# Phi scale taken across partitions by the tensor engine, the last output tiles finished on the vector engine, and loads and splits issued in a new order

A Trainium2 kernel in raw Bass, reviewed for correctness before it was run.

## The reference

~~~python
import numpy as np
import jax
import jax.numpy as jnp
def _softmax(x, axis=-1):
    return jax.nn.softmax(x, axis=axis)
def _gelu(x):
    return jax.nn.gelu(x, approximate=True)
def _silu(x):
    return jax.nn.silu(x)
def _sigmoid(x):
    return jax.nn.sigmoid(x)
def _layernorm(x, axis=-1, eps=1e-05):
    m = jnp.mean(x, axis=axis, keepdims=True)
    v = jnp.var(x, axis=axis, keepdims=True)
    return (x - m) / jnp.sqrt(v + eps)
def _scatter_add(tgt, idx, src, axis=0):
    return tgt.at[idx].add(src)
def _segment_sum(src, seg, n):
    return jax.ops.segment_sum(src, seg, n)
kernel_name = 'mk_sandwich_d1_jaxref_r4_2db92d'
def setup_inputs(seed: int=0):
    np.random.seed(seed)
    _w = jnp.asarray
    def _L0_attn_setup():
        import jax, jax.numpy as jnp
        import numpy as np
        DIM = 256
        EPS = 1e-05
        def _layernorm(x, w, b):
            mu = jnp.mean(x, axis=-1, keepdims=True)
            var = jnp.mean(jnp.square(x - mu), axis=-1, keepdims=True)
            return (x - mu) * jax.lax.rsqrt(var + EPS) * w + b
        key = jax.random.key(seed)
        ks = jax.random.split(key, 7)
        C = DIM
        x = jax.random.normal(ks[0], (4, 1024, C), dtype=jnp.float32)
        norm_w = jnp.ones((C,), dtype=jnp.float32)
        norm_b = jnp.zeros((C,), dtype=jnp.float32)
        s = 1.0 / np.sqrt(C)
        qkv_w = jax.random.uniform(ks[1], (3 * C, C), dtype=jnp.float32, minval=-s, maxval=s)
        qkv_b = jax.random.uniform(ks[2], (3 * C,), dtype=jnp.float32, minval=-s, maxval=s)
        proj_w = jax.random.uniform(ks[3], (C, C), dtype=jnp.float32, minval=-s, maxval=s)
        proj_b = jax.random.uniform(ks[4], (C,), dtype=jnp.float32, minval=-s, maxval=s)
        return {'x': x, 'norm_w': norm_w, 'norm_b': norm_b, 'qkv_w': qkv_w, 'qkv_b': qkv_b, 'proj_w': proj_w, 'proj_b': proj_b}
    _L0_attn_in = _L0_attn_setup()
    def _L0_ffn_setup():
        import jax, jax.numpy as jnp
        import numpy as np
        B, M, D = (4, 512, 256)
        N, P = (64, 32)
        key = jax.random.key(seed)
        k1, k2, k3, k4 = jax.random.split(key, 4)
        x = jax.random.normal(k1, (B, M, D), dtype=jnp.float32)
        phi = jax.random.normal(k2, (D, N, P), dtype=jnp.float32) * (1.0 / np.sqrt(D))
        W = jax.random.normal(k3, (N, D, D), dtype=jnp.float32) * (1.0 / np.sqrt(D))
        b = jax.random.normal(k4, (N, D), dtype=jnp.float32) * 0.01
        return {'x': x, 'phi': phi, 'W': W, 'b': b}
    _L0_ffn_in = _L0_ffn_setup()
    _d = {'L0_attn_x': _L0_attn_in['x'], 'L0_attn_norm_w': _L0_attn_in['norm_w'], 'L0_attn_norm_b': _L0_attn_in['norm_b'], 'L0_attn_qkv_w': _L0_attn_in['qkv_w'], 'L0_attn_qkv_b': _L0_attn_in['qkv_b'], 'L0_attn_proj_w': _L0_attn_in['proj_w'], 'L0_attn_proj_b': _L0_attn_in['proj_b'], 'L0_ffn_phi': _L0_ffn_in['phi'], 'L0_ffn_W': _L0_ffn_in['W'], 'L0_ffn_b': _L0_ffn_in['b']}
    _x0 = _d['L0_attn_x']
    _d['L0_attn_x'] = jax.random.normal(jax.random.fold_in(jax.random.key(seed), 1), (2, 2048, 256), dtype=_x0.dtype)
    del _x0
    return _d
def reference(L0_attn_x, L0_attn_norm_w, L0_attn_norm_b, L0_attn_qkv_w, L0_attn_qkv_b, L0_attn_proj_w, L0_attn_proj_b, L0_ffn_phi, L0_ffn_W, L0_ffn_b):
    def _L0_attn_ref(x, norm_w, norm_b, qkv_w, qkv_b, proj_w, proj_b):
        import jax, jax.numpy as jnp
        import numpy as np
        DIM = 256
        EPS = 1e-05
        def _layernorm(x, w, b):
            mu = jnp.mean(x, axis=-1, keepdims=True)
            var = jnp.mean(jnp.square(x - mu), axis=-1, keepdims=True)
            return (x - mu) * jax.lax.rsqrt(var + EPS) * w + b
        B, T, C = x.shape
        residual = x
        h = _layernorm(x, norm_w, norm_b)
        qkv = jnp.einsum('btc,oc->bto', h, qkv_w) + qkv_b
        q, k, v = (qkv[..., :C], qkv[..., C:2 * C], qkv[..., 2 * C:])
        attn = jnp.einsum('btc,bsc->bts', q, k) / jnp.sqrt(jnp.float32(C))
        o = jnp.einsum('bts,bsc->btc', attn, v)
        o = jnp.einsum('btc,oc->bto', o, proj_w) + proj_b
        return residual + o
    def _L0_ffn_ref(x, phi, W, b):
        import jax, jax.numpy as jnp
        import numpy as np
        B, M, D = (4, 512, 256)
        N, P = (64, 32)
        logits = jnp.einsum('bmd,dnp->bmnp', x, phi)
        dispatch = jax.nn.softmax(logits, axis=0)
        bsz, m, n, p = logits.shape
        combine = jax.nn.softmax(logits.reshape(bsz, m, n * p), axis=-1).reshape(bsz, m, n, p)
        slots = jnp.einsum('bmd,bmnp->bnpd', x, dispatch)
        y = jnp.einsum('bnpd,nde->bnpe', slots, W) + b[None, :, None, :]
        out = jnp.einsum('bnpd,bmnp->bmd', y, combine)
        return out
    x = L0_attn_x
    x = x + _layernorm(_L0_attn_ref(_layernorm(x, axis=-1), L0_attn_norm_w, L0_attn_norm_b, L0_attn_qkv_w, L0_attn_qkv_b, L0_attn_proj_w, L0_attn_proj_b), axis=-1)
    x = x + _layernorm(_L0_ffn_ref(_layernorm(x, axis=-1), L0_ffn_phi, L0_ffn_W, L0_ffn_b), axis=-1)
    return x
_drawn_inputs = setup_inputs
def setup_inputs(seed=0):
    import zlib
    import numpy as np
    out = dict(_drawn_inputs(seed))
    spreads = {'L0_attn_norm_w': (1.0, 0.2), 'L0_attn_norm_b': (0.0, 0.1)}
    factors = {'L0_attn_proj_b': 8.0, 'L0_ffn_b': 8.0}
    for name, (base, spread) in spreads.items():
        noise = np.random.default_rng([zlib.crc32(name.encode()), seed]).standard_normal(out[name].shape)
        drawn = base * np.exp(spread * noise) if base else spread * noise
        out[name] = jnp.asarray(drawn.astype(out[name].dtype))
    for name, factor in factors.items():
        out[name] = (out[name] * factor).astype(out[name].dtype)
    return out
~~~

## The kernel before

This version passed the check below.

Parts that the change does not touch are left out, as marked.

~~~python
import math
from contextlib import ExitStack
import concourse.bass as bass
from concourse import mybir
F32 = mybir.dt.float32
F16 = mybir.dt.float16
I32 = mybir.dt.int32
ALU = mybir.AluOpType
ACT = mybir.ActivationFunctionType
AX_X = mybir.AxisListType.X
AX_XY = mybir.AxisListType.XY
P = 128
EPS = 1e-5
X_SCALE = 2.0 ** 10
S_SCALE = 2.0 ** 12
E_LOG = 14 * math.log(2.0)
TOP_EXP = 13
class Arena:
    def __init__(self, tensor, words):
        self.tensor, self.words, self.at = tensor, words, 0
    def take(self, words, dtype=F32, rows=P):
        assert self.at + words <= self.words, (self.at, words, self.words)
# ... lines 23 to 25 left out
PASSED = []
# ... lines 27 to 47 left out
def build(nc, x, norm_w, norm_b, qkv_w, qkv_b, proj_wT, proj_b, phi, ffn_w, ffn_bT, out):
    B, T, C = x.shape
    N, D, _ = ffn_w.shape
    NP = phi.shape[1] * phi.shape[2]
    Q = phi.shape[2]
    NJ = T // P
    K = C // P
    KS = 3 * K
    NB = NP // 512
    NT = NP // P
    TB = 512 // P
    EP = P // Q
    GJ = 4
    XG = B * NJ // GJ
    NG = NJ // GJ
# ... lines 63 to 67 left out
    b_dram = nc.dram_tensor("expert_bias", [N, Q, D], F32, kind="Internal").ap()
    b_v = b_dram.rearrange("(t n) q e -> t (n q) e", n=EP)
    d_dram = nc.dram_tensor("logit_difference", [NJ, P, NP], F32, kind="Internal").ap()
    with ExitStack() as ctx:
        def sb(name, shape, dt=F32):
            return ctx.enter_context(nc.sbuf_tensor(name, shape, dt))
        def sem(name):
            return ctx.enter_context(nc.semaphore(name))
# ... lines 76 to 110 left out
        wbc = a.take(C)
        bbc = a.take(C)
        a.at = NJ * C
        wpT = a.take(K * C).rearrange("p (k c) -> p k c", k=K)
        G = a.take(K * C).rearrange("p (k c) -> p k c", k=K)
        U = a.take(K * C).rearrange("p (k c) -> p k c", k=K)
        S_sb = a.take(B * K * C).rearrange("p (b k c) -> p b k c", b=B, k=K)
        R = a.take(B * K * C).rearrange("p (b k c) -> p b k c", b=B, k=K)
        pb_row = a.take(C, rows=1)
        a = Arena(r_1, 6144)
        phf = a.take(K * NP).rearrange("p (k n) -> p k n", k=K)
        junk = a.take(KS * C).rearrange("p (s c) -> p s c", s=KS)
        a = Arena(r_2, 6656)
        Wt = a.take(4096).rearrange("p (w n k e) -> p w n k e", w=2, n=EP, k=K)
        xd = a.take(GJ * C).rearrange("p (j c) -> p j c", j=GJ)
        xdn = a.take(GJ * C, F16).rearrange("p (j h c) -> p j h c", j=GJ, h=2)
        a = Arena(r_1, 6144)
        tF = a.take(1024).rearrange("p (w n) -> p w n", w=2)
        thl = a.take(1024, F16).rearrange("p (w h n) -> p w h n", w=2, h=2)
# ... lines 130 to 181 left out
        psL = ctx.enter_context(nc.psum_tensor("psL", [P, 2048], F32))
        psM = ctx.enter_context(nc.psum_tensor("psM", [P, 2048], F32))
# ... lines 184 to 210 left out
        d_done, t_ready, d_copied, s_split, slots_used = (
            sem("d_done"), sem("t_ready"), sem("d_copied"), sem("s_split"), sem("slots_used"))
        d_stored = [sem(f"d_stored{i}") for i in range(2)]
        slots_evac, slots_evac_act = sem("slots_evac"), sem("slots_evac_act")
        yp_done, y_out, ymx_ready = sem("yp_done"), sem("y_out"), sem("ymx_ready")
        brow_done, brow_ready, b_stored = sem("brow_done"), sem("brow_ready"), sem("b_stored")
        b_loaded = [sem(f"b_loaded{i}") for i in range(2)]
        W2_loaded, W3_loaded, b23_loaded = sem("W2_loaded"), sem("W3_loaded"), sem("b23_loaded")
        ysum_ready, scale_ready, all_scales = sem("ysum_ready"), sem("scale_ready"), sem("all_scales")
        phi_scale, scales_ready = sem("phi_scale"), sem("scales_ready")
        yh_ready, yl_ready = sem("yh_ready"), sem("yl_ready")
        l_done, m1_ready, m0_ready, E1_ready, E0_ready = (
            sem("l_done"), sem("m1_ready"), sem("m0_ready"), sem("E1_ready"), sem("E0_ready"))
        eh_ready, el_ready = [sem(f"eh_ready{b}") for b in range(B)], [sem(f"el_ready{b}") for b in range(B)]
        eTh_loaded, eTl_loaded = [sem(f"eTh_loaded{b}") for b in range(B)], [sem(f"eTl_loaded{b}") for b in range(B)]
        comb_done = sem("comb_done")
        u_copied, u_ready, fin_ready = sem("u_copied"), sem("u_ready"), sem("fin_ready")
        dB_loaded = sem("dB_loaded")
        out_stored = [sem(f"out_stored{i}") for i in range(2)]
        y_lots = [(b, 2 * g + h) for g in range(2) for b in (1, 0) for h in range(2)]
        N_PAR = 5
        X_GROUPS = [(0, 0, 2), (0, 2, 2)] + [(b, j, GJ) for b in range(B) for j in range(0, NJ, GJ) if b + j]
        GROUP_OF = {(b, j + i): g for g, (b, j, n) in enumerate(X_GROUPS) for i in range(n)}
        Y_ORDER = [(0, 0), (0, 1), (0, 2), (0, 3), (1, 0), (1, 1), (1, 2), (0, 4), (1, 3), (0, 5), (1, 4), (0, 6), (1, 5), (0, 7), (1, 6), (1, 7)]
        X_ORDER = [(0, 0), (1, 0), (0, 1), (1, 1), (0, 2), (1, 2), (0, 3), (1, 3), (0, 4), (1, 4), (0, 5), (1, 5), (0, 6), (1, 6), (0, 7), (1, 7)]
        Y_AT = {q: i for i, q in enumerate(Y_ORDER)}
        X_AT = {q: i for i, q in enumerate(X_ORDER)}
# ... lines 238 to 240 left out
        H_BANKS = [bk[0], bk[1], psL_[0], psL_[1], bk[2], bk[3], bk[0], bk[1],
                   psL_[2], psL_[3], psL_[0], psL_[1], bk[2], bk[3], bk[2], bk[3]]
        H_AFTER = [0, 0, 0, 0, 0, 0, 2, 4, 0, 0, 6, 8, 10, 12, 26, 28]
        block = ctx.enter_context(nc.Block())
        @block.sync
        def _(sp):
            def load_x(g):
                b, j, n = X_GROUPS[g]
                sp.dma_start(xres[:, b, j:j + n, :], x_v[:, b, j:j + n, :]).then_inc(x_loaded[g], 16)
            for g in range(NG + 1):
                load_x(g)
# ... lines 252 to 265 left out
            def turn_x1(g):
                sp.wait_ge(x3l_ready, max(X_AT[1, 2 * g], X_AT[1, 2 * g + 1]) + 1)
                sp.dma_start_transpose(xx16[:, 0, g * GJ:g * GJ + GJ].rearrange("p j (g t) -> p (j g) t", t=P),
                                       x3n[:, 1, g * GJ:g * GJ + GJ].rearrange("p j h c -> p (j h c)")).then_inc(xT1_loaded, 16)
            def store_d(nb, j):
                sp.wait_ge(d_copied, nb * NJ + (j + 3))
                sp.dma_start(d_dram[j, :, bass.ds(nb * 512, 512)], dS[:, j % 2, :]).then_inc(d_stored[j % 2], 16)
            turn_xd(0); turn_xd(1); store_d(0, 0); store_d(0, 1); turn_xd(2); store_d(0, 2)
            store_d(0, 3); turn_xd(3); store_d(0, 4); store_d(0, 5); turn_x1(0); turn_xd(4)
# ... lines 275 to 278 left out
            for w in range(2):
                sp.dma_start(by[:, w], b_v[w]).then_inc(b_loaded[w], 16)
            sp.wait_ge(xhalf_done, 1)
            sp.dma_start(Wx, w_v[NT - 2]).then_inc(W2_loaded, 16)
            for w in range(2):
                sp.dma_start(byx[:, w], b_v[NT - 2 + w]).then_inc(b23_loaded, 16)
            def block_io(nb):
                for j in range(NJ):
                    store_d(nb, j)
                    if j % 4 == 3:
                        q = j // 4
                        sp.wait_ge(yp_done, (nb - 1) * TB + (q + 1))
                        sp.dma_start(Wt[:, q % 2], w_v[bass.ds((nb - 1) * TB + (q + 2), 1)].rearrange(
                            "t p n k e -> p (t n) k e")).then_inc(W_loaded[q % 2], 16)
                        sp.wait_ge(y_out, (nb - 1) * TB + (q + 3))
                        sp.dma_start(by[:, q % 2], b_v[bass.ds((nb - 1) * TB + (q + 2), 1)].rearrange(
                            "t p e -> p (t e)")).then_inc(b_loaded[q % 2], 16)
            with sp.Fori(1, NB) as nb:
                block_io(nb)
            sp.wait_ge(d_done, NB * NJ)
            sp.dma_start(dB, d_dram[0]).then_inc(dB_loaded, 16)
            sp.dma_start(Wz, w_v[NT - 1]).then_inc(W3_loaded, 16)
            def store(b, j, fin):
                wait_apart(sp, fin_ready, fin + 2)
                w = 1 - b
                sp.dma_start(out_v[:, b, bass.ds(j, 1), :].rearrange("p j c -> p (j c)"),
                             fo[:, w, :]).then_inc(out_stored[w], 16)
            def turn_E(b, j):
                wait_apart(sp, eh_ready[b], 2 * j + 2)
# ... lines 308 to 322 left out
            for i in range(2):
                sp.wait_ge(out_stored[i], 16 * (NJ + 1))
        @block.gpsimd
        def _(pool):
            own = Count(pool, pool_own)
            pool.sem_inc(fin_ready, 2)
            own.add(nc.gpsimd.memset(ident[:, :], 0.0))
            own.add(nc.gpsimd.memset(epst[:, 0:2], -0.5))
            own.add(nc.gpsimd.memset(epst[:, 2:3], -1.0))
            own.add(nc.gpsimd.memset(pb_sel[:, 0:P - 1], 0.0))
            own.add(nc.gpsimd.memset(pb_sel[:, P - 1:P], math.sqrt(C)))
            own.add(nc.gpsimd.memset(ones16[:, :], 1.0))
            own.add(nc.gpsimd.memset(half_mean, 0.5 / (Q * X_SCALE)))
            own.wait()
            nc.gpsimd.affine_select(out=ident[:, :], in_=ident[:, :], compare_op=ALU.not_equal, fill=1.0,
                                    base=0, pattern=[[-1, P]], channel_multiplier=1).then_inc(pool_const, 1)
            def rsqrt(o, v):
                n = v.shape[1]
                return nc.gpsimd.tensor_tensor(o, v, epst[:, 0:1].broadcast_to([P, n]), ALU.pow)
            def x_terms(g):
                b, j, n = X_GROUPS[g]
                tn = slice(j, j + n)
                e2, nm = ve[:, g % 2 * 8:g % 2 * 8 + n], ve[:, g % 2 * 8 + GJ:g % 2 * 8 + GJ + n]
                pool.wait_ge(stats_x, g + 1)
                if g >= 2:
                    pool.wait_ge(n1_ready, g - 1)
                own.add(nc.gpsimd.tensor_scalar(e2, mvx[:, b, tn, 1], 1.0 + EPS, EPS * EPS, ALU.mult, ALU.add))
                own.wait()
# ... lines 351 to 354 left out
            def residual_terms(b):
                e1, nm = ve[:, 16:32], ve[:, 32:48]
                if b:
                    pool.wait_ge(r0_ready, b)
                own.add(nc.gpsimd.tensor_scalar(e1, mvx[:, b, :, 1], EPS, 1.0, ALU.add, ALU.mult))
                own.add(nc.gpsimd.tensor_scalar(nm, mvx[:, b, :, 0], -1.0, 0.0, ALU.mult, ALU.add))
                own.wait()
                own.add(rsqrt(r0[:, b], e1))
                own.wait()
                nc.gpsimd.tensor_tensor(n0[:, b], nm, r0[:, b], ALU.mult).then_inc(r0_ready, 1)
            for g in range(XG + 1):
                x_terms(g)
            residual_terms(0)
            pool.wait_ge(gmax_in, 1)
            nc.gpsimd.partition_all_reduce(gm[:, 0:1], pm[:, 0:1], P, bass.bass_isa.ReduceOp.max).then_inc(gmax_out, 1)
            residual_terms(1)
            def y_terms(b, p):
                i = Y_AT[b, p]
                t2 = slice(2 * p, 2 * p + 2)
                e = ve[:, i % 2 * 2:i % 2 * 2 + 2]
                pool.wait_ge(ssq_ready, 2 * (i + 1))
                if i >= 2:
                    pool.wait_ge(ry_ready, i - 1)
                own.add(nc.gpsimd.tensor_scalar(e, ssq[:, b, t2], 1.0 / C, EPS, ALU.mult, ALU.add))
                own.wait()
                rsqrt(ry[:, b, t2], e).then_inc(ry_ready, 1)
            def x3_terms(b, p):
                i = X_AT[b, p]
                t2 = slice(2 * p, 2 * p + 2)
                o = 16 + i % 2 * 4
                e, nm = ve[:, o:o + 2], ve[:, o + 2:o + 4]
                pool.wait_ge(mv2_ready, i + 1)
                if i >= 2:
                    pool.wait_ge(r3_ready, i - 1)
                own.add(nc.gpsimd.tensor_scalar(e, mv2[:, b, t2, 1], EPS, X_SCALE ** -2, ALU.add, ALU.mult))
                own.add(nc.gpsimd.tensor_scalar(nm, mv2[:, b, t2, 0], -1.0, 0.0, ALU.mult, ALU.add))
# ... lines 391 to 394 left out
            def x3_lo(b, p):
                t2 = slice(2 * p, 2 * p + 2)
                pool.wait_ge(x3h_ready, X_AT[b, p] + 1)
                nc.gpsimd.tensor_tensor(x3n[:, b, t2, 1, :], xy[:, b, t2, :], x3n[:, b, t2, 0, :],
                                        ALU.subtract).then_inc(x3l_ready, 1)
            y_terms(0, 0); y_terms(0, 1); x3_terms(0, 0); y_terms(0, 2); x3_lo(0, 0); y_terms(0, 3)
            y_terms(1, 0); y_terms(1, 1); x3_terms(1, 0); x3_terms(0, 1); x3_terms(1, 1); x3_lo(1, 0)
            y_terms(1, 2); x3_lo(0, 1); x3_lo(1, 1); y_terms(0, 4); x3_terms(0, 2); x3_terms(1, 2)
            y_terms(1, 3); x3_terms(0, 3); x3_lo(0, 2); y_terms(0, 5); x3_lo(1, 2); x3_terms(1, 3)
            y_terms(1, 4); x3_terms(0, 4); y_terms(0, 6); x3_terms(1, 4); x3_lo(0, 3); x3_lo(1, 3)
            x3_terms(0, 5); y_terms(1, 5); x3_lo(0, 4); x3_lo(1, 4); x3_terms(1, 5); y_terms(0, 7)
            x3_terms(0, 6); y_terms(1, 6); x3_lo(0, 5); x3_lo(1, 5); x3_terms(1, 6); x3_lo(0, 6)
            x3_terms(0, 7); y_terms(1, 7); x3_lo(1, 6); x3_terms(1, 7); x3_lo(0, 7); x3_lo(1, 7)
            pool.wait_ge(ry_ready, B * NJ // 2)
            own.add(nc.gpsimd.tensor_tensor(ny.rearrange("p (b j) -> p b j", b=B), n0, ry, ALU.mult))
            for g in range(2):
                pool.wait_ge(gmax_in, 2 + g)
                nc.gpsimd.partition_all_reduce(gm[:, 1 + g:2 + g], pm[:, 1 + g:2 + g], P,
                                               bass.bass_isa.ReduceOp.max).then_inc(gmax_out, 1)
            pool.wait_ge(all_scales, 1)
            def eps_term(b, j, scales):
                w = 1 - b
                t = tl[:, w, :]
                pool.wait_ge(E1_ready if b else E0_ready, 2 * j + 2)
                own.add(nc.gpsimd.tensor_tensor(t[:, 0:2], zz[:, w, bass.ds(j, 1), :].rearrange("p j s -> p (j s)"),
                                                scales, ALU.mult))
# ... lines 421 to 426 left out
                own.wait()
            def finish(b, j, seq, n):
                w = 1 - b
                t = tl[:, w, :]
                pool.wait_ge(u_ready, seq + 3)
                own.add(nc.gpsimd.tensor_tensor(t[:, 4:5], t[:, 3:4], mvC[:, w, 1:2], ALU.add))
                own.wait()
# ... lines 434 to 436 left out
                own.wait()
                own.add(nc.gpsimd.tensor_tensor(t[:, 7:8], ny[:, bass.ds(j + b * NJ, 1)], t[:, 6:7], ALU.subtract))
                own.wait_apart()
                own.add(nc.gpsimd.tensor_scalar(fz[:, w, :], u[:, w, :], t[:, 5:6], t[:, 7:8], ALU.mult, ALU.add))
                own.wait()
                wait_apart(pool, out_stored[w], 16 * n + 16)
                nc.gpsimd.tensor_tensor(fo[:, w, :], fz[:, w, :],
                                        xres[:, b, bass.ds(j, 1), :].rearrange("p j c -> p (j c)"),
                                        ALU.add).then_inc(fin_ready, 1)
            eps_term(1, 0, s_min)
            finish(1, 0, 0, 0)
            eps_term(0, 0, s_min)
            with pool.Fori(1, NJ) as j:
                own.enter(j - 1, 18)
                finish(0, j - 1, 2 * j - 1, j - 1)
                eps_term(1, j, sg[:, 1:3])
                finish(1, j, 2 * j, j)
                eps_term(0, j, sg[:, 1:3])
                own.leave(NJ - 1)
            finish(0, NJ - 1, 2 * NJ - 1, NJ - 1)
        @block.scalar
        def _(act):
            act.dma_start(pb_row, proj_b.rearrange("(o c) -> o c", o=1)).then_inc(rows_loaded, 16)
            act.dma_start(bT[:, :, :], ffn_bT.rearrange("(k p) n -> p k n", p=P)).then_inc(rows_loaded, 16)
            act.sem_inc(d_copied, 2)
            act.sem_inc(ysum_ready, 2)
            def copy(o, i, scale=1.0):
                return nc.scalar.activation(o, i, ACT.Copy, scale=scale)
            def bias_rows():
                act.wait_ge(brow_done, 1)
                copy(b_rows, bk[1][0:N, 0:C]).then_inc(brow_ready, 1)
                act.wait_ge(brow_ready, 1)
                act.dma_start(b_dram, b_rows.unsqueeze(1).broadcast_to([N, Q, C])).then_inc(b_stored, 16)
# ... lines 470 to 476 left out
            def xT_copy(p):
                b, j = 2 * p // NJ, 2 * p % NJ
                act.wait_ge(xh_used, 2 * p + 2)
                copy(xx[:, 1 - b, j:j + 2], bk[2 + p % 2][:, :].rearrange("p (j c) -> p j c", j=2)).then_inc(xT_evac, 1)
            def weights_copy():
                act.wait_ge(wprod_done, 1)
                copy(G, bk[0][:, :].rearrange("p (k c) -> p k c", k=K)).then_inc(wprod_evac, 1)
                act.wait_ge(wprod_done, 2)
                copy(U, bk[1][:, :].rearrange("p (k c) -> p k c", k=K)).then_inc(wprod_evac, 1)
            def S_copy(b):
                act.wait_ge(xh_used, NJ * (b + 1))
                copy(S_sb[:, b, 1, P:], psL[:, (2 * b + 1) * 512:(2 * b + 1) * 512 + P]).then_inc(S_evac, 1)
                copy(S_sb[:, b, 0, :], psL[:, 2 * b * 512:2 * b * 512 + C]).then_inc(S_evac, 1)
            def T_copy(b):
                o = (2 * b + 1) * 512 + C
                act.wait_ge(T_done, b + 1)
                copy(S_sb[:, b, 1, 0:P], psL[:, o:o + P]).then_inc(T_evac, 1)
            def R_copy(b):
                act.wait_ge(R_done, b + 1)
                copy(R[:, b], psL[:, 2 * b * 512:(2 * b + 1) * 512].rearrange("p (k c) -> p k c", k=K)).then_inc(R_evac, 1)
            def A_copy(b):
                act.wait_ge(A_done, b + 1)
# ... lines 499 to 517 left out
            def x3_hi(b, p):
                t2 = slice(2 * p, 2 * p + 2)
                act.wait_ge(x3_ready, X_AT[b, p] + 1)
                copy(x3n[:, b, t2, 0, :], xy[:, b, t2, :]).then_inc(x3h_ready, 1)
            def xd_hi(p):
                t2 = slice(2 * (p % 2), 2 * (p % 2) + 2)
                act.wait_ge(xd_ready, p + 1)
                if p >= 2:
                    act.wait_ge(xdT_loaded[p - 2], 16)
                copy(xdn[:, t2, 0, :], xd[:, t2]).then_inc(xdh_ready, 1)
            def tanh(nb, j):
                act.wait_ge(d_done, nb * NJ + (j + 1))
                act.wait_ge(s_split, nb * NJ + (j + 1))
                nc.scalar.activation(tF[:, j % 2, :], bk[j % 2][:, :], ACT.Tanh, scale=khalf).then_inc(t_ready, 1)
            def d_copy(nb, j):
                act.wait_ge(d_stored[j % 2], nb * (8 * NJ) + (16 * (j // 2) + 16))
                copy(dS[:, j % 2, :], bk[j % 2][:, :]).then_inc(d_copied, 1)
            def token_sums_copy():
                act.wait_ge(xs_done, 1)
                for b in range(B):
                    copy(xsum[:, b], bk[2 + b][:, :]).then_inc(xs_copied, 1)
            def half_sums_copy():
                act.wait_ge(xhalf_done, 1)
                copy(xhalf, bk[2][:, 0:K * B]).then_inc(xhalf_ready, 1)
            act.wait_ge(ones_ready, 1)
            for p in range(B * NJ // 2):
                xhat(2 * p)
                xhat(2 * p + 1)
                if p == 8:
                    S_copy(0)
                if p >= 2:
                    xT_copy(p - 2)
                if p == 4:
                    bias_rows()
                if p == 9:
# ... lines 553 to 575 left out
            tanh(0, 14); d_copy(0, 14); tanh(0, 15); d_copy(0, 15); half_sums_copy()
            def y_sum(i, p, out, done):
                act.wait_ge(y_out, i + 3)
                nc.scalar.activation(out, yf[:, :, bass.ds(i, 1), :].rearrange("p b t c -> p b (t c)"), ACT.Abs,
                                     accum_out=ymx[:, bass.ds(i, 1)]).then_inc(done, 1)
            def y_hi(i):
                b, h = y_lots[i]
                g = i // 4
                act.wait_ge(scale_ready, g + 1)
                out = yh0[:, b, 4 * h:4 * h + 4] if g == 0 else yhl1[:, b, 4 * h - 8:4 * h - 4, 0]
                nc.scalar.activation(out, yf[:, b, 4 * h:4 * h + 4, :], ACT.Identity,
                                     scale=sg[:, 1 + g:2 + g]).then_inc(yh_ready, 1)
            def block_act(nb, last):
                for j in range(NJ):
# ... lines 590 to 631 left out
            def next_dB(j):
                act.wait_ge(m0_ready, j + 1)
                act.dma_start(dB, d_dram[bass.ds(j + 1, 1)].rearrange("j p n -> p (j n)")).then_inc(dB_loaded, 16)
            def comb_act(j, last):
                batch1_E(j, False)
# ... lines 637 to 647 left out
            def first_u_copy(b):
                act.wait_ge(comb_done, 2 - b)
                copy(u[:, 1 - b, :], bk[3 - b][:, 0:C], scale=rho[:, 0:1]).then_inc(u_copied, 1)
            def y_sum3(q):
                act.wait_ge(yp_done, (NB - 1) * TB + 2)
# ... lines 653 to 656 left out
                act.wait_ge(d_stored[i], 16 * (NB * NJ // 2 + 1))
            act.wait_ge(m1_ready, 1)
            expo(1, 0, 0)
            expo(1, 0, 1)
            hi(1, 0, 0)
            y_sum3(0)
            hi(1, 0, 1)
            y_sum3(1)
            next_dB(0)
            y_sum3(2)
            y_sum3(3)
            expo(0, 0, 0)
            expo(0, 0, 1)
            act.wait_ge(yp_done, NB * TB)
            hi(0, 0, 0)
            hi(0, 0, 1)
            y_hi(4)
            y_hi(5)
            act.wait_ge(el_ready[1], 2)
            act.wait_ge(m1_ready, 2)
            expo(1, 1, 0)
            expo(1, 1, 1)
            y_hi(6)
            y_hi(7)
            act.wait_ge(eTh_loaded[1], 16)
            hi(1, 1, 0)
            hi(1, 1, 1)
            act.wait_ge(all_scales, 1)
            first_u_copy(1)
            next_dB(1)
            act.wait_ge(el_ready[0], 2)
            expo(0, 1, 0)
            expo(0, 1, 1)
# ... lines 690 to 699 left out
        def _(dve):
            own = Count(dve, dve_own)
            V = nc.vector
# ... lines 703 to 706 left out
            for i in range(2):
                dve.sem_inc(d_stored[i], 16)
                dve.sem_inc(out_stored[i], 16)
            V.memset(xbuf[:, :, C - 1:C], 1.0).then_inc(ones_ready, 1)
            own.add(V.memset(elog, E_LOG))
            def stats(g):
# ... lines 713 to 729 left out
            def centre_projection():
# ... lines 731 to 733 left out
                own.wait()
                V.tensor_tensor(wpT, wpT, wm.unsqueeze(2).broadcast_to([P, K, C]), ALU.subtract).then_inc(wprime_ready, 1)
            def proj_bias():
                dve.wait_ge(rows_loaded, 32)
# ... lines 738 to 753 left out
            proj_bias()
            weight_scale()
            stats(5)
            bias_columns()
            primed_weights()
            centre_projection()
            stats(6)
            stats(7)
            stats(8)
            def pow2_scale(i, done):
                c = slice(i, i + 1)
                own.add(V.tensor_scalar(gm[:, c], gm[:, c], 2.0 ** -100, None, ALU.max))
                own.wait()
                own.add(V.tensor_scalar(gm[:, c].bitcast(I32), gm[:, c].bitcast(I32), 0x7F800000, None, ALU.bitwise_and))
                own.wait()
                own.add(V.tensor_scalar(isg[:, c], gm[:, c], 2.0 ** -TOP_EXP, None, ALU.mult))
                own.wait()
                V.reciprocal(sg[:, c], isg[:, c]).then_inc(done, 1)
            dve.wait_ge(phi_loaded, 16)
            V.tensor_reduce(pm[:, 0:1], phf.rearrange("p k n -> p (k n)"), AX_X, ALU.max,
                            apply_absolute_value=True).then_inc(gmax_in, 1)
            dve.wait_ge(gmax_out, 1)
            pow2_scale(0, phi_scale)
            dve.wait_ge(phi_scale, 1)
            own.add(V.tensor_scalar(kap[:, 0:1], isg[:, 0:1], 1.0 / X_SCALE, None, ALU.mult))
            own.add(V.tensor_scalar(kap[:, 1:2], isg[:, 0:1], -1.0 / X_SCALE, None, ALU.mult))
            own.add(V.tensor_scalar(khalf, isg[:, 0:1], 0.5 / X_SCALE, None, ALU.mult))
            own.add(V.tensor_scalar(phs[:, 0], phf, sg[:, 0:1], None, ALU.mult))
            own.wait()
            V.scalar_tensor_tensor(phs[:, 1].rearrange("p k n -> p (k n)"), phf.rearrange("p k n -> p (k n)"),
                                   sg[:, 0:1], phs[:, 0].rearrange("p k n -> p (k n)"), ALU.mult,
                                   ALU.subtract).then_inc(phi_split, 1)
            def add_x(b, p):
                i = Y_AT[b, p]
# ... lines 788 to 794 left out
            def split(nb, j):
# ... lines 796 to 799 left out
                V.scalar_tensor_tensor(thl[:, j % 2, 1], tF[:, j % 2], S_SCALE, thl[:, j % 2, 0],
                                       ALU.mult, ALU.subtract).then_inc(s_split, 1)
            def residual(b, p):
                dve.wait_ge(ry_ready, Y_AT[b, p] + 1)
# ... lines 804 to 817 left out
            def xd_diff(p):
                t2, o2 = slice(2 * p, 2 * p + 2), slice(2 * (p % 2), 2 * (p % 2) + 2)
                dve.wait_ge(x3_ready, max(X_AT[0, p], X_AT[1, p]) + 1)
                if p >= 2:
                    dve.wait_ge(xdl_ready, p - 1)
                V.tensor_tensor(xd[:, o2], xy[:, 0, t2, :], xy[:, 1, t2, :], ALU.subtract).then_inc(xd_ready, 1)
            def xd_lo(p):
                o2 = slice(2 * (p % 2), 2 * (p % 2) + 2)
                dve.wait_ge(xdh_ready, p + 1)
                V.tensor_tensor(xdn[:, o2, 1, :], xd[:, o2], xdn[:, o2, 0, :], ALU.subtract).then_inc(xdl_ready, 1)
            add_x(0, 0); add_x(0, 1); residual(0, 0); stats_x2(0, 0); add_x(0, 2); residual(0, 1)
            add_x(0, 3); residual(0, 2); add_x(1, 0); add_x(1, 1); residual(0, 3); residual(1, 0)
# ... lines 830 to 841 left out
            def block_dve(nb, last):
                for j in range(1, NJ):
                    split(nb, j)
                    if j % 4 == 2:
                        y_bias((nb - 1) * TB + j // 4, j // 4, bk[2 + j // 4 % 2], by[:, j // 4 % 2],
                               b_loaded[j // 4 % 2], (nb - 1) * (8 * TB) + (16 * (j // 8) + 16))
                    if last and j == 1:
                        top_of(0)
                    if last and j == 3:
                        dve.wait_ge(gmax_out, 2)
                        pow2_scale(1, scale_ready)
                    if last and j in (6, 8, 10, 12):
                        y_lo((j - 6) // 2)
                if not last:
                    split(nb + 1, 0)
                    slots_out(nb, range(2 * K))
            def top_of(g):
                dve.wait_ge(ysum_ready, 8 * g + 10)
                V.tensor_reduce(pm[:, 1 + g:2 + g], ymx[:, 8 * g:8 * g + 8], AX_X, ALU.max).then_inc(gmax_in, 1)
            def slots_out(nb, halves, first=False):
                dve.wait_ge(slots_used, nb * NJ + (NJ + 2))
                if first:
                    dve.wait_ge(xhalf_ready, 1)
                for i in halves:
                    k, b = i // 2, i % 2
                    V.tensor_scalar(slT[:, k, :, b, :],
                                    psL[:, i * 512:(i + 1) * 512].rearrange("p (n q) -> p n q", q=Q),
                                    (0.5 - b) / (X_SCALE * S_SCALE), xhalf[:, i:i + 1],
                                    ALU.mult, ALU.add).then_inc(slots_evac, 1)
            def y_bias(i, q, bank, rows, loaded, value):
                dve.wait_ge(yp_done, i + 1)
                wait_apart(dve, loaded, value)
                V.tensor_tensor(yf[:, :, bass.ds(i, 1), :].rearrange("p b t c -> p b (t c)"),
                                bank.rearrange("p (b c) -> p b c", b=B),
                                rows.unsqueeze(1).broadcast_to([P, B, C]), ALU.add).then_inc(y_out, 1)
            def y_bias3(q):
                if q < 2:
# ... lines 879 to 881 left out
            def y_lo(i):
# ... lines 883 to 885 left out
                if i < 4:
                    V.scalar_tensor_tensor(yl0[:, b, t4], yf[:, b, t4, :], sg[:, 1:2], yh0[:, b, t4],
                                           ALU.mult, ALU.subtract).then_inc(yl_ready, 1)
                else:
                    u4 = slice(4 * h - 8, 4 * h - 4)
                    V.scalar_tensor_tensor(yhl1[:, b, u4, 1, :], yf[:, b, t4, :], sg[:, 2:3], yhl1[:, b, u4, 0, :],
                                           ALU.mult, ALU.subtract).then_inc(yl_ready, 1)
            split(1, 0)
            slots_out(0, range(2 * K), True)
# ... lines 895 to 983 left out
            add_max(0, 3)
            maxima(0, 1, m0_ready)
            lo(1, 0, 0)
            y_bias3(2)
            lo(1, 0, 1)
            y_bias3(3)
            l_max(1, 0)
            top_of(1)
            l_max(1, 1)
            dve.wait_ge(gmax_out, 3)
            pow2_scale(2, scale_ready)
            all_scale()
            l_max(1, 2)
            l_max(1, 3)
            dve.wait_ge(all_scales, 1)
            maxima(1, 0, m1_ready)
            y_lo(4)
            y_lo(5)
            lo(0, 0, 0)
            lo(0, 0, 1)
            differences(1, False)
            y_lo(6)
            y_lo(7)
            lows(1, 1)
            first_tail(1)
            lows(0, 1)
            first_tail(0)
            with dve.Fori(2, NJ) as j:
                own.enter(j - 2, 12)
                comb_dve(j)
                own.leave(NJ - 2)
            tail(1, 2 * NJ - 2)
            tail(0, 2 * NJ - 1)
        @block.tensor
        def _(pe):
            mm = nc.tensor.matmul
            pe.sem_inc(slots_used, 2)
            pe.wait_ge(pool_const, 1)
            def bias_rows():
                pe.wait_ge(rows_loaded, 32)
                for k in range(K):
                    ins = mm(bk[1][0:N, k * P:(k + 1) * P], bT[:, k, :], ident[:, :], start=True, stop=True)
                ins.then_inc(brow_done, 1)
# ... lines 1027 to 1045 left out
                    mm(psL[:, o:o + C - k * P], xbuf[:, t % 4, k * P:(k + 1) * P], xbuf[:, t % 4, k * P:],
                       start=(j == 0), stop=(j == NJ - 1))
                p = t // 2
                if t % 2 == 0 and p >= 2:
                    pe.wait_ge(xT_evac, p - 1)
                for k in range(K):
                    o = t % 2 * C + k * P
                    ins = nc.tensor.transpose(bk[2 + p % 2][:, o:o + P], xbuf[:, t % 4, k * P:(k + 1) * P], ident[:, :])
                ins.then_inc(xh_used, 1)
            def T_step(b):
                pe.wait_ge(S_evac, K * (b + 1))
                o = (2 * b + 1) * 512 + C
                nc.tensor.transpose(psL[:, o:o + P], S_sb[:, b, 0, P:], ident[:, :]).then_inc(T_done, 1)
            def R_step(b):
                pe.wait_ge(wprod_evac, 2)
                o = 2 * b * 512
                for i in (1, 0):
                    if i == 0:
                        pe.wait_ge(T_evac, b + 1)
# ... lines 1065 to 1090 left out
                if t == 7:
                    bias_rows()
                if t == NJ + 1:
                    weight_products()
                    T_step(0)
                if t == NJ + 3:
                    R_step(0)
                if t == NJ + 5:
                    A_step(0)
            h_pair(0, 0); T_step(1); h_pair(0, 1); R_step(1); h_pair(0, 2); A_step(1)
            h_pair(0, 3); h_pair(1, 0); h_pair(1, 1); h_pair(1, 2); h_pair(0, 4); h_pair(1, 3)
            h_pair(0, 5); h_pair(1, 4); h_pair(0, 6); h_pair(1, 5)
            def d_tile(nb, j):
                pe.wait_ge(d_copied, nb * NJ + (j + 1))
                for k in range(K):
                    for hx, hp in ((0, 0), (0, 1), (1, 0)):
                        ins = mm(bk[j % 2][:, :], xxT[:, 1, j, hx, k, :], phs[:, hp, k, bass.ds(nb * 512, 512)],
                                 start=(k == 0 and hx + hp == 0), stop=(k == K - 1 and hx == 1))
                ins.then_inc(d_done, 1)
# ... lines 1110 to 1138 left out
            def slots_first(j):
                if j == 0:
                    pe.wait_ge(y_added, 24)
                pe.wait_ge(x3l_ready, max(X_AT[0, j // 2], X_AT[1, j // 2]) + 1)
                slots(0, j)
            def token_sums():
# ... lines 1145 to 1275 left out
def kernel(**inputs):
# ... lines 1277 to 1293 left out
    for name, a in laid.items():
        a = np.ascontiguousarray(a)
        arrays[f"in_{name}"] = a
        args.append(nc.dram_tensor(f"in_{name}", a.shape, mybir.dt.from_np(a.dtype), kind="ExternalInput").ap())
    out = nc.dram_tensor("out", laid["x"].shape, F32, kind="ExternalOutput").ap()
# ... lines 1299 to 1302 left out
~~~

## The change

The change shortens three waits in a hand-synchronised kernel. The maximum of |phi| no longer goes through a GpSimd all-reduce: PE turns the per-partition maxima into a row, DVE reduces it, and a one-row matmul broadcasts the result. For the last token tile of each batch, GpSimd computes only the reciprocal standard deviation, while DVE prepares `xres + ny` early and then applies the normalisation and the final add. The expert weight load, the `y_hi`/`y_lo` splits and two `expo` calls move earlier, and a dummy ScalarE copy runs before the first real activation.

~~~diff
--- before.py
+++ after.py
@@ -116,8 +116,9 @@
         U = a.take(K * C).rearrange("p (k c) -> p k c", k=K)
         S_sb = a.take(B * K * C).rearrange("p (b k c) -> p b k c", b=B, k=K)
         R = a.take(B * K * C).rearrange("p (b k c) -> p b k c", b=B, k=K)
         pb_row = a.take(C, rows=1)
+        one_row = a.take(P, rows=1)
         a = Arena(r_1, 6144)
         phf = a.take(K * NP).rearrange("p (k n) -> p k n", k=K)
         junk = a.take(KS * C).rearrange("p (s c) -> p s c", s=KS)
         a = Arena(r_2, 6656)
@@ -216,9 +217,11 @@
         brow_done, brow_ready, b_stored = sem("brow_done"), sem("brow_ready"), sem("b_stored")
         b_loaded = [sem(f"b_loaded{i}") for i in range(2)]
         W2_loaded, W3_loaded, b23_loaded = sem("W2_loaded"), sem("W3_loaded"), sem("b23_loaded")
         ysum_ready, scale_ready, all_scales = sem("ysum_ready"), sem("scale_ready"), sem("all_scales")
-        phi_scale, scales_ready = sem("phi_scale"), sem("scales_ready")
+        rstd_ready = sem("rstd_ready")
+        phi_max, phi_row, phi_top, phi_spread, phi_scale = (
+            sem("phi_max"), sem("phi_row"), sem("phi_top"), sem("phi_spread"), sem("phi_scale"))
         yh_ready, yl_ready = sem("yh_ready"), sem("yl_ready")
         l_done, m1_ready, m0_ready, E1_ready, E0_ready = (
             sem("l_done"), sem("m1_ready"), sem("m0_ready"), sem("E1_ready"), sem("E0_ready"))
         eh_ready, el_ready = [sem(f"eh_ready{b}") for b in range(B)], [sem(f"el_ready{b}") for b in range(B)]
@@ -284,13 +287,14 @@
                 sp.dma_start(byx[:, w], b_v[NT - 2 + w]).then_inc(b23_loaded, 16)
             def block_io(nb):
                 for j in range(NJ):
                     store_d(nb, j)
-                    if j % 4 == 3:
-                        q = j // 4
+                    q = j // 4
+                    if j % 4 == 2:
                         sp.wait_ge(yp_done, (nb - 1) * TB + (q + 1))
                         sp.dma_start(Wt[:, q % 2], w_v[bass.ds((nb - 1) * TB + (q + 2), 1)].rearrange(
                             "t p n k e -> p (t n) k e")).then_inc(W_loaded[q % 2], 16)
+                    if j % 4 == 3:
                         sp.wait_ge(y_out, (nb - 1) * TB + (q + 3))
                         sp.dma_start(by[:, q % 2], b_v[bass.ds((nb - 1) * TB + (q + 2), 1)].rearrange(
                             "t p e -> p (t e)")).then_inc(b_loaded[q % 2], 16)
             with sp.Fori(1, NB) as nb:
@@ -331,8 +335,9 @@
             own.add(nc.gpsimd.memset(epst[:, 2:3], -1.0))
             own.add(nc.gpsimd.memset(pb_sel[:, 0:P - 1], 0.0))
             own.add(nc.gpsimd.memset(pb_sel[:, P - 1:P], math.sqrt(C)))
             own.add(nc.gpsimd.memset(ones16[:, :], 1.0))
+            own.add(nc.gpsimd.memset(one_row, 1.0))
             own.add(nc.gpsimd.memset(half_mean, 0.5 / (Q * X_SCALE)))
             own.wait()
             nc.gpsimd.affine_select(out=ident[:, :], in_=ident[:, :], compare_op=ALU.not_equal, fill=1.0,
                                     base=0, pattern=[[-1, P]], channel_multiplier=1).then_inc(pool_const, 1)
@@ -364,10 +369,8 @@
                 nc.gpsimd.tensor_tensor(n0[:, b], nm, r0[:, b], ALU.mult).then_inc(r0_ready, 1)
             for g in range(XG + 1):
                 x_terms(g)
             residual_terms(0)
-            pool.wait_ge(gmax_in, 1)
-            nc.gpsimd.partition_all_reduce(gm[:, 0:1], pm[:, 0:1], P, bass.bass_isa.ReduceOp.max).then_inc(gmax_out, 1)
             residual_terms(1)
             def y_terms(b, p):
                 i = Y_AT[b, p]
                 t2 = slice(2 * p, 2 * p + 2)
@@ -407,9 +410,9 @@
             x3_terms(0, 7); y_terms(1, 7); x3_lo(1, 6); x3_terms(1, 7); x3_lo(0, 7); x3_lo(1, 7)
             pool.wait_ge(ry_ready, B * NJ // 2)
             own.add(nc.gpsimd.tensor_tensor(ny.rearrange("p (b j) -> p b j", b=B), n0, ry, ALU.mult))
             for g in range(2):
-                pool.wait_ge(gmax_in, 2 + g)
+                pool.wait_ge(gmax_in, 1 + g)
                 nc.gpsimd.partition_all_reduce(gm[:, 1 + g:2 + g], pm[:, 1 + g:2 + g], P,
                                                bass.bass_isa.ReduceOp.max).then_inc(gmax_out, 1)
             pool.wait_ge(all_scales, 1)
             def eps_term(b, j, scales):
@@ -442,19 +445,30 @@
                 wait_apart(pool, out_stored[w], 16 * n + 16)
                 nc.gpsimd.tensor_tensor(fo[:, w, :], fz[:, w, :],
                                         xres[:, b, bass.ds(j, 1), :].rearrange("p j c -> p (j c)"),
                                         ALU.add).then_inc(fin_ready, 1)
+            def last_rsqrt(b):
+                w = 1 - b
+                t = tl[:, w, :]
+                pool.wait_ge(u_ready, 2 * NJ - 2 + w + 3)
+                own.add(nc.gpsimd.tensor_tensor(t[:, 4:5], t[:, 3:4], mvC[:, w, 1:2], ALU.add))
+                own.wait()
+                rsqrt(t[:, 5:6], t[:, 4:5]).then_inc(rstd_ready, 1)
             eps_term(1, 0, s_min)
             finish(1, 0, 0, 0)
             eps_term(0, 0, s_min)
-            with pool.Fori(1, NJ) as j:
+            with pool.Fori(1, NJ - 1) as j:
                 own.enter(j - 1, 18)
                 finish(0, j - 1, 2 * j - 1, j - 1)
                 eps_term(1, j, sg[:, 1:3])
                 finish(1, j, 2 * j, j)
                 eps_term(0, j, sg[:, 1:3])
-                own.leave(NJ - 1)
-            finish(0, NJ - 1, 2 * NJ - 1, NJ - 1)
+                own.leave(NJ - 2)
+            finish(0, NJ - 2, 2 * NJ - 3, NJ - 2)
+            eps_term(1, NJ - 1, sg[:, 1:3])
+            last_rsqrt(1)
+            eps_term(0, NJ - 1, sg[:, 1:3])
+            last_rsqrt(0)
         @block.scalar
         def _(act):
             act.dma_start(pb_row, proj_b.rearrange("(o c) -> o c", o=1)).then_inc(rows_loaded, 16)
             act.dma_start(bT[:, :, :], ffn_bT.rearrange("(k p) n -> p k n", p=P)).then_inc(rows_loaded, 16)
@@ -539,8 +553,9 @@
             def half_sums_copy():
                 act.wait_ge(xhalf_done, 1)
                 copy(xhalf, bk[2][:, 0:K * B]).then_inc(xhalf_ready, 1)
             act.wait_ge(ones_ready, 1)
+            copy(tl[:, 0, 0:1], xbuf[:, 0, C - 1:C])
             for p in range(B * NJ // 2):
                 xhat(2 * p)
                 xhat(2 * p + 1)
                 if p == 8:
@@ -662,23 +677,23 @@
             y_sum3(0)
             hi(1, 0, 1)
             y_sum3(1)
             next_dB(0)
+            expo(0, 0, 0)
             y_sum3(2)
+            expo(0, 0, 1)
             y_sum3(3)
-            expo(0, 0, 0)
-            expo(0, 0, 1)
             act.wait_ge(yp_done, NB * TB)
             hi(0, 0, 0)
             hi(0, 0, 1)
             y_hi(4)
             y_hi(5)
+            y_hi(6)
+            y_hi(7)
             act.wait_ge(el_ready[1], 2)
             act.wait_ge(m1_ready, 2)
             expo(1, 1, 0)
             expo(1, 1, 1)
-            y_hi(6)
-            y_hi(7)
             act.wait_ge(eTh_loaded[1], 16)
             hi(1, 1, 0)
             hi(1, 1, 1)
             act.wait_ge(all_scales, 1)
@@ -759,22 +774,24 @@
             centre_projection()
             stats(6)
             stats(7)
             stats(8)
-            def pow2_scale(i, done):
+            def pow2_scale(i, top, done):
                 c = slice(i, i + 1)
-                own.add(V.tensor_scalar(gm[:, c], gm[:, c], 2.0 ** -100, None, ALU.max))
+                own.add(V.tensor_scalar(gm[:, c], top, 2.0 ** -100, None, ALU.max))
                 own.wait()
                 own.add(V.tensor_scalar(gm[:, c].bitcast(I32), gm[:, c].bitcast(I32), 0x7F800000, None, ALU.bitwise_and))
                 own.wait()
                 own.add(V.tensor_scalar(isg[:, c], gm[:, c], 2.0 ** -TOP_EXP, None, ALU.mult))
                 own.wait()
                 V.reciprocal(sg[:, c], isg[:, c]).then_inc(done, 1)
             dve.wait_ge(phi_loaded, 16)
             V.tensor_reduce(pm[:, 0:1], phf.rearrange("p k n -> p (k n)"), AX_X, ALU.max,
-                            apply_absolute_value=True).then_inc(gmax_in, 1)
-            dve.wait_ge(gmax_out, 1)
-            pow2_scale(0, phi_scale)
+                            apply_absolute_value=True).then_inc(phi_max, 1)
+            dve.wait_ge(phi_row, 1)
+            V.tensor_reduce(gm[0:1, 0:1], bk[0][0:1, 0:P], AX_X, ALU.max).then_inc(phi_top, 1)
+            dve.wait_ge(phi_spread, 1)
+            pow2_scale(0, bk[0][:, C:C + 1], phi_scale)
             dve.wait_ge(phi_scale, 1)
             own.add(V.tensor_scalar(kap[:, 0:1], isg[:, 0:1], 1.0 / X_SCALE, None, ALU.mult))
             own.add(V.tensor_scalar(kap[:, 1:2], isg[:, 0:1], -1.0 / X_SCALE, None, ALU.mult))
             own.add(V.tensor_scalar(khalf, isg[:, 0:1], 0.5 / X_SCALE, None, ALU.mult))
@@ -847,10 +864,10 @@
                                b_loaded[j // 4 % 2], (nb - 1) * (8 * TB) + (16 * (j // 8) + 16))
                     if last and j == 1:
                         top_of(0)
                     if last and j == 3:
-                        dve.wait_ge(gmax_out, 2)
-                        pow2_scale(1, scale_ready)
+                        dve.wait_ge(gmax_out, 1)
+                        pow2_scale(1, gm[:, 1:2], scale_ready)
                     if last and j in (6, 8, 10, 12):
                         y_lo((j - 6) // 2)
                 if not last:
                     split(nb + 1, 0)
@@ -989,10 +1006,10 @@
             y_bias3(3)
             l_max(1, 0)
             top_of(1)
             l_max(1, 1)
-            dve.wait_ge(gmax_out, 3)
-            pow2_scale(2, scale_ready)
+            dve.wait_ge(gmax_out, 2)
+            pow2_scale(2, gm[:, 2:3], scale_ready)
             all_scale()
             l_max(1, 2)
             l_max(1, 3)
             dve.wait_ge(all_scales, 1)
@@ -1000,21 +1017,36 @@
             y_lo(4)
             y_lo(5)
             lo(0, 0, 0)
             lo(0, 0, 1)
-            differences(1, False)
             y_lo(6)
             y_lo(7)
+            differences(1, False)
             lows(1, 1)
             first_tail(1)
             lows(0, 1)
             first_tail(0)
             with dve.Fori(2, NJ) as j:
                 own.enter(j - 2, 12)
                 comb_dve(j)
                 own.leave(NJ - 2)
+            def last_base(b):
+                w = 1 - b
+                dve.wait_ge(fin_ready, 2 * NJ - 3 + w)
+                own.add(V.tensor_scalar(fz[:, w, :], xres[:, b, NJ - 1, :], ny[:, NJ - 1 + b * NJ:NJ + b * NJ], None, ALU.add))
+            def last_out(b):
+                w = 1 - b
+                dve.wait_ge(rstd_ready, 1 + w)
+                own.add(V.tensor_scalar(u[:, w, :], u[:, w, :], mvC[:, w, 0:1], tl[:, w, 5:6], ALU.subtract, ALU.mult))
+                own.wait()
+                dve.wait_ge(out_stored[w], 16 * NJ)
+                V.tensor_tensor(fo[:, w, :], u[:, w, :], fz[:, w, :], ALU.add).then_inc(fin_ready, 1)
             tail(1, 2 * NJ - 2)
+            last_base(1)
+            last_base(0)
+            last_out(1)
             tail(0, 2 * NJ - 1)
+            last_out(0)
         @block.tensor
         def _(pe):
             mm = nc.tensor.matmul
             pe.sem_inc(slots_used, 2)
@@ -1051,8 +1083,15 @@
                 for k in range(K):
                     o = t % 2 * C + k * P
                     ins = nc.tensor.transpose(bk[2 + p % 2][:, o:o + P], xbuf[:, t % 4, k * P:(k + 1) * P], ident[:, :])
                 ins.then_inc(xh_used, 1)
+            def phi_turn():
+                pe.wait_ge(phi_max, 1)
+                pe.wait_ge(wprod_evac, 1)
+                nc.tensor.transpose(bk[0][0:1, 0:P], pm[:, 0:1], ident[:, :]).then_inc(phi_row, 1)
+            def phi_broadcast():
+                pe.wait_ge(phi_top, 1)
+                mm(bk[0][:, C:C + 1], one_row, gm[0:1, 0:1], start=True, stop=True).then_inc(phi_spread, 1)
             def T_step(b):
                 pe.wait_ge(S_evac, K * (b + 1))
                 o = (2 * b + 1) * 512 + C
                 nc.tensor.transpose(psL[:, o:o + P], S_sb[:, b, 0, P:], ident[:, :]).then_inc(T_done, 1)
@@ -1096,8 +1135,13 @@
                 if t == NJ + 3:
                     R_step(0)
                 if t == NJ + 5:
                     A_step(0)
+                if t == NJ + 2:
+                    phi_turn()
+                if t == NJ + 4:
+                    phi_broadcast()
+            pe.wait_ge(phi_scale, 1)
             h_pair(0, 0); T_step(1); h_pair(0, 1); R_step(1); h_pair(0, 2); A_step(1)
             h_pair(0, 3); h_pair(1, 0); h_pair(1, 1); h_pair(1, 2); h_pair(0, 4); h_pair(1, 3)
             h_pair(0, 5); h_pair(1, 4); h_pair(0, 6); h_pair(1, 5)
             def d_tile(nb, j):
~~~

## The check

The check is the build for the chip, then a run in the instruction-level simulator with its race detector on. The run must end, and the outputs must be finite and agree with the reference within bounds. The ways it can end:

A. it passes
B. a data race: two accesses to the same memory (SBUF, PSUM or DRAM) that nothing orders, a PSUM bank conflict among them
C. a semaphore race: a wait that different increments can meet, or an increment or clear that is not ordered with a wait and can change what the wait sees
D. deadlock or hang: instructions wait on each other for ever, whether the build finds the cycle, the simulator stops, or the run times out
E. NaN or inf turns up in an output or on the way
F. wrong values: finite, but they differ from the reference by more than the check allows
G. a read of memory that was never written or still holds another tile's data, or an access out of bounds
H. the build refuses the kernel: no space, an operand or instruction that the hardware rules do not allow, or a check of the builder such as low-precision accumulation
I. the chip stops the program with an error

## The review, before the run

**`fz` in the new tail (least trusted).** GpSimd's `finish` writes `fz[:, w, :]` and reads it again for `fo`. The new `last_base(b)` on DVE overwrites the same slot. The last `finish` calls before it are (1, NJ-2) with seq 28 on slot 0, and (0, NJ-2) with seq 29 on slot 1.

`fin_ready` starts at 2 (`pool.sem_inc(fin_ready, 2)`), so the finish with seq s raises it to s+3. SP's `wait_apart(sp, fin_ready, fin + 2)` carries that offset. Slot 0 is therefore free at 31 and slot 1 at 32. The code waits for `2 * NJ - 3 + w`, which is 29 and 30. Those values prove only seq 26 and seq 27, two finishes too early for each slot.

Slot 0 may be rescued. `tail(1, 30)` consumes a `u[:, 0]` that could not safely be refilled before finish 28 had read the old one. Slot 1 has no such cover, because `last_base(0)` runs before `tail(0, 2 * NJ - 1)`.

`rstd_ready` does come after finish 29 in GpSimd order, but it is waited for only in `last_out`, after the `fz` write. In the shown code nothing orders DVE's write of `fz[:, 1]` after GpSimd's write and read in `finish(0, NJ - 2, 2 * NJ - 3, NJ - 2)`. Some elided chain through SP could do so, but a one-tile-ahead pipeline makes that unlikely.

**Rest of the tail.**
- `last_rsqrt` waits `u_ready` at 33 and 34, equal to seq+3. `rstd_ready` reaches 1 and then 2, matching `1 + w`.
- `fo` waits `out_stored[w]` at 16*16 = 256: the initial 16 plus fifteen stores. This matches the old `16 * n + 16`.
- The algebra agrees: (u − mean)·rstd + (xres + ny).
- The GpSimd loop keeps 18 own increments per trip, and `leave(NJ - 2)` matches its 14 trips.
- `fin_ready` now has two incrementing engines. DVE's first increment follows `rstd_ready`, which follows finish 29 in GpSimd's order, so store waits keep their meaning if one engine's increments arrive in order.

**Phi maximum.**
- `bk[0]`: `phi_turn` waits `wprod_evac` 1, the G copy. DVE reduces after `phi_row`, PE writes column C after `phi_top`, and DVE reads after `phi_spread`.
- PE's `wait_ge(phi_scale, 1)` protects `bk[0]` before `h_pair(0, 0)`. `A_step(0)` is not fully visible; the bank plan points to psL.
- `gm[0:1, 0:1]` is overwritten only after the broadcast has read it.
- `one_row` ends at word 4096+1536+2048+256+128 = 8064. It is set before `pool_const`, which PE waits on.
- Shapes [128,1] to [1,128] and [1,128]ᵀ·[1,1] are legal, and multiplying by 1.0 keeps the value.
- No cycle appears. At t = 18 PE has released 19 tiles, enough for ACT to reach `weights_copy` if it sits at p = 9 or 10. DVE's statistics do not visibly need later PE work.
- `gmax_in` and `gmax_out` are renumbered consistently to 1 and 2.

**Weight load at j % 4 == 2.** The guard `yp_done` is unchanged, so `Wt` reuse stays safe. With SP held before store 4q+3, PE can still reach `d_tile` 4q+6, well past the point where DVE's `y_bias` expects `yp`.

**Reordering.** `y_hi(6/7)` move before ACT's wait for the second `m1_ready`, and `y_lo(6/7)` move before `differences(1, False)`; neither waits in a cycle. `expo(0, 0, ·)` still follows `next_dB(0)`, which waits `m0_ready`. `expo(0, 0, 0)` now comes before `y_sum3(2)` and `expo(0, 0, 1)` before `y_sum3(3)`, so any buffer alias with the last weights or with a scratch output matters here; those lines are not shown.

**Dummy copy.** `copy(tl[:, 0, 0:1], …)` follows `ones_ready` and carries no increment of its own. Later ACT increments come long before GpSimd writes `tl`.

Chances: A 22%, B 62%, C 5%, D 4%, E 1%, F 2%, G 1%, H 2%, I 1%.

Forecast: B

## The result

The version failed with a data race.

~~~text
RaceCondition: Single-core race (core 0)
WRITE(r_2) without proper synchronization with prior op READ(r_2) which is Pool instruction #475, but this WRITE is only synchronized with Pool instructions through #465.
Prior Instruction I-943 :  PL TensorTensor out=[dt.float32@r_2_set+4864:[[6656, 128], [1, 256]]] in=[dt.float32@r_2_set+5376:[[6656, 128], [1, 256]], dt.float32@xres_set+3584:[[8192, 128], [1, 256]]] op=AluOpType.add  update:S[fin_ready]++1
Current Instruction I-2932 : DVE TensorScalarPtr wait:S[fin_ready]>=30 out=[dt.float32@r_2_set+5376:[[6656, 128], [1, 256]]] in=[dt.float32@xres_set+3840:[[8192, 128], [1, 256]], dt.float32@small_set+421:[[732, 128], [1, 1]]] op0=AluOpType.add reverse0=False op1=AluOpType.bypass reverse1=False apply_transpose=False is_tensor_scalar_addr=False is_scalar_tensor_tensor=False is_tensor_tensor_scan=False negate_second_output=False  update:S[dve_own]++1
~~~

## The repair

A later version passed the same check. Against the failing version:

~~~diff
--- before.py
+++ after.py
@@ -1025,19 +1025,19 @@
             first_tail(1)
             lows(0, 1)
             first_tail(0)
             with dve.Fori(2, NJ) as j:
                 own.enter(j - 2, 12)
                 comb_dve(j)
                 own.leave(NJ - 2)
             def last_base(b):
                 w = 1 - b
-                dve.wait_ge(fin_ready, 2 * NJ - 3 + w)
+                dve.wait_ge(fin_ready, 2 * NJ - 1 + w)
                 own.add(V.tensor_scalar(fz[:, w, :], xres[:, b, NJ - 1, :], ny[:, NJ - 1 + b * NJ:NJ + b * NJ], None, ALU.add))
             def last_out(b):
                 w = 1 - b
                 dve.wait_ge(rstd_ready, 1 + w)
                 own.add(V.tensor_scalar(u[:, w, :], u[:, w, :], mvC[:, w, 0:1], tl[:, w, 5:6], ALU.subtract, ALU.mult))
                 own.wait()
                 dve.wait_ge(out_stored[w], 16 * NJ)
                 V.tensor_tensor(fo[:, w, :], u[:, w, :], fz[:, w, :], ALU.add).then_inc(fin_ready, 1)
             tail(1, 2 * NJ - 2)
~~~

## Why

The fault is one wait value in the new `last_base`:

`dve.wait_ge(fin_ready, 2 * NJ - 3 + w)`

**What the value proves.** `NJ` is 2048 / 128 = 16. `fin_ready` does not start at zero: GpSimd runs `pool.sem_inc(fin_ready, 2)`. The finish with sequence number s therefore brings it to s + 3.

The GpSimd loop `pool.Fori(1, NJ - 1)` makes 14 trips, j = 1 to 14. In trip j = 14, `finish(0, j - 1, 2 * j - 1, j - 1)` has s = 27 and brings `fin_ready` to 30. `finish(1, j, 2 * j, j)` has s = 28 and brings it to 31. After the loop, `finish(0, NJ - 2, 2 * NJ - 3, NJ - 2)` has s = 29 and brings it to 32.

`last_base(0)` has w = 1 and overwrites `fz[:, 1, :]`. The last earlier user of that slot is s = 29, so the safe value is 32. The code waits for 30, which s = 27 already meets. The value is s + 1 for the finish that matters, which would fit a semaphore starting at zero. `last_base(1)` has the same error on slot 0: it waits for 29 and needs 31.

**How this gives the message.** The prior instruction reads `r_2` at +5376 and `xres` at +3584. Since 3584 = 14 * 256, it is the final add into `fo` for batch 0, j = 14, which is s = 29. The current instruction writes the same +5376, reads `xres` at +3840 = 15 * 256, and carries `wait:S[fin_ready]>=30`. It is the write of `last_base(0)`. In that run the read came first, but no semaphore required it.

In DVE program order `last_base(0)` stands before `last_out(1)`. The wait on `rstd_ready`, which does come after s = 29 in GpSimd's program, is therefore too late to help.

**Why slot 1 was reported and not slot 0.** `last_base(1)` runs first on DVE and was not reported, so something other than its own wait ordered it. The message says DVE was synchronised with GpSimd through #465, ten before #475. Half a loop trip has nine own increments (18 / 2) and one add into `fo`. If the numbers count only those instructions, #465 is the add of s = 28, the last use of slot 0. That fits, but the chain that carries the order passes through lines left out and is not settled here.

**The repair.** It changes only that wait, to `2 * NJ - 1 + w`. The values become 31 and 32, exactly s + 3 for s = 28 and 29. Inside `finish`, `own.wait()` stands between the write of `fz` and the add that reads it, and the add carries the increment. The new wait therefore orders DVE after both GpSimd accesses. This cures the fault: the overwrite now really waits for the last reader. The passing check also shows that the later wait makes no cycle.

The phi maximum on PE, `block_io`, the dummy copy and the moved `expo`, `y_hi` and `y_lo` calls were left as they were, and the repaired version passed with them. What the longer wait costs in time is not shown.

## On a chip

Harm is possible: if DVE's write lands between GpSimd's write and read of `fz[:, 1, :]`, the output tile of batch 0, j = 14 is wrong, and if it lands before GpSimd's write, tile j = 15 is wrong. This rests on the code and on the Trainium skill's "Trainium Architecture — The Big Picture", which says that engines run in parallel and synchronise only through semaphores. How often a chip's timing would allow it is not shown; in the simulated run the read came first.

## The review in hindsight

The review forecast B and named the place the tool reported. The deciding step was counting `fin_ready` from its initial 2: "the finish with seq s raises it to s+3", so slots 0 and 1 need 31 and 32 while the code waits for 29 and 30.

It also closed the obvious way out by noting that `rstd_ready` "is waited for only in `last_out`, after the `fz` write".

It separated the two slots, expecting slot 0 to be possibly covered and slot 1 not. The run reported slot 1 alone. The reason given for slot 0, the reuse of `u[:, 0]`, agrees with the report but is not confirmed by it.

## What to carry to other kernels

When a new wait is added on an existing semaphore, work out its value from the semaphore's initial increments as well as the producer's sequence number, and compare it with the waits already there. When work moves to another engine and writes a buffer the old engine used, find the last access, read or write, to that exact slot, loop epilogue included, and check that the wait can be met only after it has completed. A wait that comes after the write in the same engine's program does not protect that write.
